# A change to a kernel

A Trainium2 kernel in Tile for eight cores. Each change is traced through the code before it is run; then its result is given, and at the end why.

## The kernel

This version passes the check below. Lines that stand in the diff are not repeated here, as marked.

~~~python
import numpy as np
import ml_dtypes
import concourse.bass as bass
from concourse import mybir
from concourse.libnrt import (
    PhysicalAddress,
    get_dma_mask_from_physical,
    logical_to_physical_core_id,
)
F32 = mybir.dt.float32
BF = mybir.dt.bfloat16
H = mybir.dt.float16
U32 = mybir.dt.uint32
ALU = mybir.AluOpType
ACTF = mybir.ActivationFunctionType
AX = mybir.AxisListType
# ... lines 17 to 55 stand in the diff
    me = arm.logical
    rank = me % 8
    dst = me - rank + (rank ^ 1)
    ps, pd = _phys(arm, me), _phys(arm, dst)
    return PhysicalAddress.from_phys(pd), get_dma_mask_from_physical(ps, pd)
def _phys(arm, logical):
    return logical_to_physical_core_id(logical, arm.node_id_4, trn_type="TRN2")
def kernel(tc, ins, outs):
    nc = tc.nc
    v, s, g, te, sy = nc.vector, nc.scalar, nc.gpsimd, nc.tensor, nc.sync
    tab_np, cst_np = _tables()
    tab_d = nc.inline_tensor(tab_np, name="tab_d")
    cst_d = nc.inline_tensor(cst_np, name="cst_d")
# ... lines 69 to 249 stand in the diff
            te.transpose(psg[:, c, :], gw[:, c * 128 : (c + 1) * 128], cst[0:12, 0:12])
        v.tensor_copy(gT[:], psg[:])
        psl = psB.tile([128, 2, 8], F32, name="psb")
        for c in range(4):
# ... lines 254 to 260 stand in the diff
        v.tensor_tensor(lg[:], psl[:, 0, :], t8[:], op=ALU.subtract)
        v.scalar_tensor_tensor(lg[:], lg[:], rs0[:], gb[:], op0=ALU.mult, op1=ALU.add)
        def top(lg):
            m8 = wk.tile([128, 8], F32, name="m8")
            i8 = wk.tile([128, 8], U32, name="i8")
            f8 = wk.tile([128, 8], F32, name="f8")
            v.max(m8[:], lg)
            v.max_index(i8[:], m8[:], lg)
            v.tensor_copy(f8[:], i8[:])
            return m8, f8
# ... lines 271 to 381 stand in the diff
        v.tensor_tensor(df[:, 0:1], m8[:, 1:2], m8[:, 0:1], op=ALU.subtract)
        s.activation(df[:, 1:2], df[:, 0:1], ACTF.Exp)
        v.tensor_scalar(df[:, 2:3], df[:, 1:2], 1.0, None, op0=ALU.add)
        v.reciprocal(df[:, 3:4], df[:, 2:3])
        g4 = wk.tile([128, 2, 4], F32, name="g4")
        v.tensor_scalar(df[:, 2:3], df[:, 3:4], 4.0, None, op0=ALU.mult)
        v.tensor_scalar(g4[:, 0, :], iota8[:, 0:4], f8[:, 1:2], df[:, 1:2], op0=ALU.is_equal, op1=ALU.mult)
        v.scalar_tensor_tensor(g4[:, 1, :], iota8[:, 0:4], f8[:, 0:1], g4[:, 0, :], op0=ALU.is_equal, op1=ALU.add)
# ... lines 390 to 408 stand in the diff
~~~

## The check

Each version is built for the chip and then run in the instruction-level simulator with its race detector on. The run must end, and the outputs must be finite and agree with the reference within bounds. A version can fail by a data race, a semaphore race, a deadlock, NaN or inf, wrong values, a read of memory that it has not written, or a refusal by the build. The simulator fills memory that was never written with NaN and refuses most reads of bytes that still belong to an earlier tile. Tile gives a tile its slot at its first write; tiles of one tag take their slots in the order in which the code first writes them, while other ready work may be reordered; a deadlock over slots is found when the kernel is built.

## Change 1, to the kernel above

~~~diff
--- before.py
+++ after.py
@@ -17,39 +17,38 @@
 NEG = -1.0e30
 EPS = 1e-5
 def input_shard_spec():
-    return {"L0_attn_x": (("core_a", "core_b"), None, None)}
+    return {
+        "L0_attn_x": (("core_a", "core_b"), None, None),
+        "L0_attn_wq": ("hbm", None),
+        "L0_attn_wk": ("hbm", None),
+        "L0_attn_wv": ("hbm", None),
+        "L1_attn_w_qkv": ("hbm", None),
+        "L1_attn_b_qkv": ("hbm",),
+    }
 def _tables():
-    pos = np.arange(256)
-    th = pos.astype(np.float32)
+    p = np.arange(128)
+    th = np.arange(256).astype(np.float32)
     inv = (1.0 / np.float32(1e6) ** (np.arange(0, 16, 2, dtype=np.float32) / np.float32(16))).astype(np.float32)
     fr = (th[:, None] * inv[None, :]).astype(np.float32)
     emb = np.concatenate([fr, fr], -1)
     c1, s1 = np.cos(emb), np.sin(emb)
     s1 = np.concatenate([-s1[:, :8], s1[:, 8:]], -1)
     c0, s0 = np.cos(th), np.sin(th)
-    tab = np.zeros((8, 128, 48), np.float32)
-    p = np.arange(128)
-    for pid in range(8):
-        h = pid & 1
-        own = np.arange(128) + 128 * h
-        oth = np.arange(128) + 128 * (1 - h)
-        t = tab[pid]
-        t[:, 0], t[:, 1], t[:, 2] = c0[own], s0[own], -s0[own]
-        t[:, 3], t[:, 4], t[:, 5] = c0[oth], s0[oth], -s0[oth]
-        t[:, 6] = NEG if h == 0 else 0.0
-        even = ((p % 32) < 16).astype(np.float32)
-        t[:, 7], t[:, 8] = 0.25 * even, 0.25 * (1 - even)
-        t[:, 9], t[:, 10] = even / 16, (1 - even) / 16
-        t[:, 11] = -0.5
-        t[:, 16:32] = c1[own]
-        t[:, 32:48] = s1[own]
-    tab = tab.reshape(8 * 128, 48)
+    tab = np.zeros((128, 80), np.float32)
+    even = ((p % 32) < 16).astype(np.float32)
+    for b in range(2):
+        r = p + 128 * b
+        tab[:, 3 * b], tab[:, 3 * b + 1], tab[:, 3 * b + 2] = c0[r], s0[r], -s0[r]
+        tab[:, 16 + 16 * b : 32 + 16 * b] = c1[r]
+        tab[:, 48 + 16 * b : 64 + 16 * b] = s1[r]
+    tab[:, 6], tab[:, 7] = 0.25 * even, 0.25 * (1 - even)
+    tab[:, 8], tab[:, 9] = even / 16, (1 - even) / 16
     cst = np.zeros((128, 648), np.float32)
     cst[:, 0:128] = np.eye(128)
     cst[:, 128:256] = np.where(p[None, :] > p[:, None], NEG, 0)
     cst[:, 256:384] = np.where(p[:, None] > p[None, :], NEG, 0)
-    cst[0::32, 384:640] = -1
-    cst[1::32, 512:640] = 1
+    cst[0::32, 384:512] = -1
+    cst[1::32, 512:640] = -1
     cst[:, 640:648] = np.arange(8)[None, :]
     return tab, cst.astype(ml_dtypes.bfloat16)
 def _pair_target(arm):
@@ -69,181 +68,250 @@
     x = ins["L0_attn_x"]
     out = outs[0]
     groups = [list(range(8))]
-    pid = sy.partition_id()
-    half = pid % 2
+    ENG = mybir.EngineType
     with (
         tc.sbuf_pool(name="one", bufs=1) as one,
         tc.sbuf_pool(name="wk", bufs=2) as wk,
-        tc.psum_pool(name="psA", bufs=2) as psA,
-        tc.psum_pool(name="psB", bufs=3) as psB,
+        tc.psum_pool(name="psA", bufs=5) as psA,
+        tc.psum_pool(name="psB", bufs=1) as psB,
+        tc.psum_pool(name="psO", bufs=1) as psO,
         tc.psum_pool(name="psY", bufs=1) as psY,
     ):
         xt = [one.tile([128, 512], BF, name=f"x{b}") for b in range(2)]
-        sy.dma_start(out=xt[0][:], in_=x[0, bass.ds(half * 128, 128), :])
-        sy.dma_start(out=xt[1][:], in_=x[0, bass.ds(128 - half * 128, 128), :])
-        tab = one.tile([128, 48], F32, name="tab")
-        sy.dma_start(out=tab[:], in_=tab_d[bass.ds(pid * 128, 128), :])
+        sy.dma_start(out=xt[0][:], in_=x[0, 0:128, :])
+        s.dma_start(out=xt[1][:], in_=x[0, 128:256, :])
         cst = one.tile([128, 648], BF, name="cst")
         s.dma_start(out=cst[:], in_=cst_d[:, :])
+        tab = one.tile([128, 80], F32, name="tab")
+        s.dma_start(out=tab[:], in_=tab_d[:, :])
         def wT(name, src, rows):
             t = one.tile([128, 4, rows], BF, name=name)
             sy.dma_start_transpose(out=t[:], in_=src)
             return t
-        wkT = wT("wkT", ins["L0_attn_wk"][:, :], 512)
-        wqT = wT("wqT", ins["L0_attn_wq"][:, :], 512)
-        wvT = wT("wvT", ins["L0_attn_wv"][:, :], 512)
-        xTo = wT("xTo", xt[0][:], 128)
+        wkT = wT("wkT", ins["L0_attn_wk"][:, :], 256)
+        wqT = wT("wqT", ins["L0_attn_wq"][:, :], 256)
+        wvT = wT("wvT", ins["L0_attn_wv"][:, :], 256)
+        half = sy.partition_id() % 2
+        xo_ = one.tile([128, 512], BF, name="xown")
+        sy.dma_start(out=xo_[:], in_=x[0, bass.ds(half * 128, 128), :])
+        xTo = wT("xTo", xo_[:], 128)
         ewT = [wT(f"ewT{e}", ins["L0_ffn_expert_w"][e, :, :], 512) for e in range(8)]
         woT = wT("woT", ins["L0_attn_wo"][:, :], 512)
-        wqkvT = wT("wqkvT", ins["L1_attn_w_qkv"][:, :], 768)
+        wqkvT = wT("wqkvT", ins["L1_attn_w_qkv"][:, :], 384)
         aT = wT("aT", ins["L1_ffn_A"][:, :, :].flatten_outer_dims(), 64)
+        wdT = wT("wdT", ins["L1_attn_w_dense"][:, :], 512)
         gw = one.tile([12, 512], BF, name="gw")
-        g.dma_start(out=gw[0:8, :], in_=ins["L0_ffn_gate_w"][:, :])
-        g.dma_start(out=gw[8:12, :], in_=ins["L1_ffn_router_w"][:, :])
         gb = one.tile([128, 8], BF, name="gb")
-        g.dma_start(out=gb[:], in_=ins["L0_ffn_gate_b"][:].unsqueeze(0).to_broadcast([128, 8]))
         eb = one.tile([8, 512], BF, name="eb")
-        g.dma_start(out=eb[:], in_=ins["L0_ffn_expert_b"][:, :])
-        bq = one.tile([1, 768], BF, name="bq")
-        g.dma_start(out=bq[:], in_=ins["L1_attn_b_qkv"][:].unsqueeze(0))
+        bq = one.tile([1, 384], BF, name="bq")
         bd = one.tile([1, 512], BF, name="bd")
-        g.dma_start(out=bd[:], in_=ins["L1_attn_b_dense"][:].unsqueeze(0))
         bn = one.tile([128, 4, 4, 16], BF, name="bn")
+        s.dma_start(out=gw[0:8, :], in_=ins["L0_ffn_gate_w"][:, :])
+        s.dma_start(out=gw[8:12, :], in_=ins["L1_ffn_router_w"][:, :])
+        s.dma_start(out=gb[:], in_=ins["L0_ffn_gate_b"][:].unsqueeze(0).to_broadcast([128, 8]))
+        s.dma_start(out=eb[:], in_=ins["L0_ffn_expert_b"][:, :])
+        sy.dma_start(out=bq[:], in_=ins["L1_attn_b_qkv"][:].unsqueeze(0))
+        sy.dma_start(out=bd[:], in_=ins["L1_attn_b_dense"][:].unsqueeze(0))
         for e in range(4):
-            g.dma_start(out=bn[:, :, e, :], in_=ins["L1_ffn_B"][e, :, :].rearrange("(o p) r -> p o r", p=128))
-        wdn = one.tile([128, 4, 512], BF, name="wdn")
-        s.dma_start(out=wdn[:], in_=ins["L1_attn_w_dense"][:, :].rearrange("(o p) c -> p o c", p=128))
+            sy.dma_start(out=bn[:, :, e, :], in_=ins["L1_ffn_B"][e, :, :].rearrange("(o p) r -> p o r", p=128))
         idb = cst[:, 0:128]
         triS, triT = cst[:, 128:256], cst[:, 256:384]
-        sel = cst[:, 384:640].rearrange("p (b k) -> p b k", b=2)
+        sel = cst[:, 384:640].rearrange("p (e k) -> p e k", e=2)
         idh = one.tile([128, 128], H, name="idh")
         v.tensor_copy(idh[:], idb)
-        iota8 = one.tile([128, 8], F32, name="iota8")
-        v.tensor_copy(iota8[:], cst[:, 640:648])
-        onesb = one.tile([128, 128], BF, name="onesb")
-        v.memset(onesb[:], 1.0)
-        onesz = one.tile([128, 2, 32], BF, name="onesz")
-        v.memset(onesz[:], 0.0)
-        v.memset(onesz[:, 0, 0:16], 1.0)
-        v.memset(onesz[:, 1, 16:32], 1.0)
-        om = tab[:, 6:7]
-        mpads = []
-        for i in range(2):
-            t = one.tile([128, 2, 4, 32], BF, name=f"mpad{i}")
-            g.memset(t[:], 0.0)
-            v.tensor_copy(t[:, :, :, 1], om.unsqueeze(2).to_broadcast([128, 2, 4]))
-            mpads.append(t)
+        mhalf = one.tile([128, 1], F32, name="mhalf")
+        v.memset(mhalf[:], -0.5)
         def layernorm(src, name):
             st = wk.tile([128, 6], F32, name="st")
             mv = one.tile([128, 2], F32, name="mv" + name)
             v.bn_stats(st[:], src)
             v.bn_aggr(mv[:], st[:])
+            rs = one.tile([128, 1], F32, name="rs" + name)
             ve = wk.tile([128, 1], F32, name="ve")
-            rs = one.tile([128, 1], F32, name="rs" + name)
             v.tensor_scalar(ve[:], mv[:, 1:2], EPS, None, op0=ALU.add)
-            g.tensor_tensor(rs[:], ve[:], tab[:, 11:12], op=ALU.pow)
+            g.tensor_tensor(rs[:], ve[:], mhalf[:], op=ALU.pow)
+            return mv, rs
+        def normed(src, mv, rs, name):
             xn = one.tile([128, 512], H, name="xn" + name)
             v.tensor_scalar(xn[:], src, mv[:, 0:1], rs[:], op0=ALU.subtract, op1=ALU.mult)
-            return xn, mv, rs
-        def transpose4(dst, src, ident, dt, copy):
-            ps = psB.tile([128, 4, 128], dt, name="psb")
+            return xn
+        def transpose4(dst, src, copy):
+            ps = psA.tile([128, 4, 128], H, name="psa")
             for c in range(4):
-                te.transpose(ps[:, c, :], src[:, c * 128 : (c + 1) * 128], ident)
+                te.transpose(ps[:, c, :], src[:, c * 128 : (c + 1) * 128], idh[:])
             copy(dst, ps[:])
         def vcopy(d, a):
             v.tensor_copy(d, a)
         def scopy(d, a):
             s.activation(d, a, ACTF.Copy)
+        ms = tc.manual_schedule(engines={ENG.PE})
+        ms.__enter__()
         xnT = one.tile([128, 4, 2, 128], H, name="xnT")
-        ln = []
+        stats = [layernorm(xt[b][:], f"0{b}") for b in range(2)]
         for b in range(2):
-            r = layernorm(xt[b][:], f"0{b}")
-            ln.append(r)
-            transpose4(xnT[:, :, b, :], r[0][:], idh[:], H, scopy)
-        def proj(w, b, cols=512):
-            ps = psB.tile([128, 512], F32, name="psb")
-            for c in range(4):
-                te.matmul(ps[:], lhsT=xnT[:, c, b, :], rhs=w[:, c, :], start=c == 0, stop=c == 3)
+            xn = normed(xt[b][:], *stats[b], f"0{b}")
+            transpose4(xnT[:, :, b, :], xn[:], scopy)
+        iota8 = one.tile([128, 8], F32, name="iota8")
+        g.tensor_copy(iota8[:], cst[:, 640:648])
+        onesb = one.tile([128, 128], BF, name="onesb")
+        g.memset(onesb[:], 1.0)
+        mpad = one.tile([128, 2, 2, 4, 32], BF, name="mpad")
+        g.memset(mpad[:], 0.0)
+        va0 = one.tile([128, 2, 16, 17], H, name="va0")
+        g.memset(va0[:, :, :, 16:17], 1.0)
+        va1 = one.tile([128, 2, 4, 17], H, name="va1")
+        g.memset(va1[:, :, :, 16:17], 1.0)
+        def proj(w):
+            ps = psA.tile([128, 2, 256], F32, name="psa")
+            for b in range(2):
+                for c in range(4):
+                    te.matmul(ps[:, b, :], lhsT=xnT[:, c, b, :], rhs=w[:, c, :], start=c == 0, stop=c == 3, skip_group_check=True)
             return ps
-        def rope0(ps, b):
-            a = wk.tile([128, 256, 2], F32, name="ra")
-            o = wk.tile([128, 256, 2], H, name="ro")
-            pv = ps[:].rearrange("p (n t) -> p n t", t=2)
-            s.activation(a[:], pv, ACTF.Copy, scale=tab[:, 3 * b : 3 * b + 1])
-            v.scalar_tensor_tensor(o[:, :, 0], pv[:, :, 1], tab[:, 3 * b + 2 : 3 * b + 3], a[:, :, 0], op0=ALU.mult, op1=ALU.add)
-            v.scalar_tensor_tensor(o[:, :, 1], pv[:, :, 0], tab[:, 3 * b + 1 : 3 * b + 2], a[:, :, 1], op0=ALU.mult, op1=ALU.add)
-            return o[:].rearrange("p n t -> p (n t)")
-        kT = one.tile([128, 4, 2, 128], H, name="kT0")
-        qz = one.tile([128, 4, 2, 128], H, name="qz0")
-        def make_qz(dst, src, mcol):
-            ps = psB.tile([128, 4, 128], H, name="psb")
-            for c in range(4):
-                te.transpose(ps[:, c, :], src[:, c * 128 : (c + 1) * 128], idh[:])
-            v.tensor_scalar(dst[:, :, 0, :], ps[:], tab[:, mcol : mcol + 1], None, op0=ALU.mult)
-            s.activation(dst[:, :, 1, :], ps[:], ACTF.Copy, scale=tab[:, mcol + 1 : mcol + 2])
-        for b in range(2):
-            kr = rope0(proj(wkT, b), b)
-            transpose4(kT[:, :, b, :], kr, idh[:], H, vcopy)
-        qr = rope0(proj(wqT, 0), 0)
-        make_qz(qz, qr, 7)
-        vz = []
-        for b in range(2):
-            t = one.tile([128, 16, 2, 32], H, name=f"vz0{b}")
-            g.memset(t[:], 0.0)
-            ps = proj(wvT, b)
-            pv = ps[:].rearrange("p (n e d) -> p n e d", e=2, d=16)
-            s.activation(t[:, :, 0, 0:16], pv[:, :, 0, :], ACTF.Copy)
-            v.tensor_copy(t[:, :, 1, 16:32], pv[:, :, 1, :])
-            vz.append(t)
-        def attention(name, qz, kt_of, vz_of):
-            ctxT = one.tile([128, 4, 128], H, name="ctxT" + name)
-            for j in range(4):
-                mp = mpads[j % 2]
-                for h in range(2):
-                    pS = psA.tile([128, 2, 2, 2, 128], F32, name="psa")
-                    for gi in range(2):
-                        gg = 2 * h + gi
-                        r = slice(32 * gg, 32 * gg + 32)
-                        te.matmul(pS[:, gi, :, 0, :], lhsT=idb, rhs=triS.unsqueeze(1).to_broadcast([128, 2, 128]), start=True, stop=False, skip_group_check=True)
-                        for e in range(2):
-                            te.matmul(pS[:, gi, e, :, :], lhsT=qz[r, j, e, :], rhs=kt_of(j)[r, :, :], start=False, stop=True, skip_group_check=True)
-                    mx = wk.tile([128, 2, 2, 2], F32, name="mx")
-                    v.tensor_reduce(mx[:], pS[:], axis=AX.X, op=ALU.max)
-                    v.scalar_tensor_tensor(
-                        mp[:, :, 2 * h : 2 * h + 2, 0].rearrange("p e g -> p g e"),
-                        mx[:, :, :, 1], om, mx[:, :, :, 0], op0=ALU.add, op1=ALU.max)
+        def rope0(ps, name):
+            o = one.tile([128, 2, 128, 2], H, name=name)
+            for b in range(2):
+                a = wk.tile([128, 128, 2], F32, name="ra")
+                pv = ps[:, b, :].rearrange("p (n t) -> p n t", t=2)
+                s.activation(a[:], pv, ACTF.Copy, scale=tab[:, 3 * b : 3 * b + 1])
+                v.scalar_tensor_tensor(o[:, b, :, 0], pv[:, :, 1], tab[:, 3 * b + 2 : 3 * b + 3], a[:, :, 0], op0=ALU.mult, op1=ALU.add)
+                v.scalar_tensor_tensor(o[:, b, :, 1], pv[:, :, 0], tab[:, 3 * b + 1 : 3 * b + 2], a[:, :, 1], op0=ALU.mult, op1=ALU.add)
+            return o[:].rearrange("p b n t -> p b (n t)")
+        def make_kT(src, name):
+            ps = psA.tile([128, 2, 2, 128], H, name="psa")
+            for b in range(2):
+                for j in range(2):
+                    te.transpose(ps[:, j, b, :], src[:, b, j * 128 : (j + 1) * 128], idh[:])
+            kT = one.tile([128, 2, 2, 128], H, name=name)
+            scopy(kT[:], ps[:])
+            return kT
+        def make_qz(src, mcol, name):
+            ps = psA.tile([128, 2, 2, 128], H, name="psa")
+            for b in range(2):
+                for j in range(2):
+                    te.transpose(ps[:, j, b, :], src[:, b, j * 128 : (j + 1) * 128], idh[:])
+            qz = one.tile([128, 2, 2, 2, 128], H, name=name)
+            v.tensor_scalar(qz[:, :, 0, :, :], ps[:], tab[:, mcol : mcol + 1], None, op0=ALU.mult)
+            s.activation(qz[:, :, 1, :, :], ps[:], ACTF.Copy, scale=tab[:, mcol + 1 : mcol + 2])
+            return qz
+        psk = proj(wkT)
+        psq = proj(wqT)
+        kr = rope0(psk, "kr0")
+        psv = proj(wvT)
+        qr = rope0(psq, "qr0")
+        kT0 = make_kT(kr, "kT0")
+        qz0 = make_qz(qr, 6, "qz0")
+        scopy(va0[:, :, :, 0:16], psv[:].rearrange("p b (h d) -> p b h d", d=16))
+        def attention(name, kT, qz, va_of, fill):
+            ctx = one.tile([128, 2, 256], H, name="ctx" + name)
+            ctxT = one.tile([128, 2, 2, 128], H, name="ctxT" + name)
+            mT = one.tile([128, 2, 2, 128], BF, name="mT" + name)
+            rows = [slice(32 * i, 32 * i + 32) for i in range(4)]
+            pts = {}
+            def bank():
+                return psA.tile([128, 2, 2, 128], F32, name="psa")
+            def s_b0(gp):
+                ps = [bank(), bank()]
+                for p in range(2):
+                    te.matmul(ps[p][:].rearrange("a b c k -> a (b c) k"), lhsT=idb, rhs=triS.unsqueeze(1).to_broadcast([128, 4, 128]), start=True, stop=False, skip_group_check=True)
+                for j in range(2):
+                    for e in range(2):
+                        for p in range(2):
+                            r = rows[2 * gp + p]
+                            te.matmul(ps[p][:, j, e, :], lhsT=qz[r, j, e, 0, :], rhs=kT[r, j, 0, :], start=False, stop=True, skip_group_check=True)
+                for p in range(2):
+                    v.tensor_reduce(mpad[:, :, 0, 2 * gp + p, 0:2], ps[p][:], axis=AX.X, op=ALU.max)
+            def s_b1(j, gp):
+                ps = [bank(), bank()]
+                for p in range(2):
+                    te.matmul(ps[p][:, :, 1, :], lhsT=idb, rhs=triS.unsqueeze(1).to_broadcast([128, 2, 128]), start=True, stop=False, skip_group_check=True)
+                for e in range(2):
+                    for p in range(2):
+                        r = rows[2 * gp + p]
+                        te.matmul(ps[p][:, e, :, :], lhsT=qz[r, j, e, 1, :], rhs=kT[r, j, :, :], start=False, stop=True, skip_group_check=True)
+                for p in range(2):
+                    v.tensor_reduce(mpad[:, j, 1, 2 * gp + p, 0:2], ps[p][:].rearrange("a e b k -> a e (b k)"), axis=AX.X, op=ALU.max)
+            def m_t(j):
                 pm = psB.tile([128, 2, 128], BF, name="psb")
+                for b in range(2):
+                    te.transpose(pm[:, b, :], mpad[:, j, b, :, :].rearrange("p g r -> p (g r)"), idb)
+                scopy(mT[:, j, :, :], pm[:])
+            def t_k1(gp):
+                ps = [bank(), bank()]
+                for p in range(2):
+                    te.matmul(ps[p][:].rearrange("a b c k -> a (b c) k"), lhsT=idb, rhs=triT.unsqueeze(1).to_broadcast([128, 4, 128]), start=True, stop=False, skip_group_check=True)
+                for j in range(2):
+                    for p in range(2):
+                        r = rows[2 * gp + p]
+                        te.matmul(ps[p][:, j, :, :], lhsT=kT[r, j, 1, :], rhs=qz[r, j, :, 1, :], start=False, stop=False, skip_group_check=True)
                 for e in range(2):
-                    te.transpose(pm[:, e, :], mp[:, e, :, :].rearrange("p g r -> p (g r)"), idb)
-                mT = wk.tile([128, 2, 128], BF, name="mT")
-                v.tensor_copy(mT[:], pm[:])
-                pO = psB.tile([128, 2, 128], F32, name="psb")
-                pts = []
-                for h in range(2):
-                    pT = psA.tile([128, 2, 2, 2, 128], F32, name="psa")
-                    for gi in range(2):
-                        gg = 2 * h + gi
-                        r = slice(32 * gg, 32 * gg + 32)
-                        te.matmul(pT[:, gi, 0, :, :], lhsT=idb, rhs=triT.unsqueeze(1).to_broadcast([128, 2, 128]), start=True, stop=False, skip_group_check=True)
-                        for bk in range(2):
-                            te.matmul(pT[:, gi, bk, :, :], lhsT=kt_of(j)[r, bk, :], rhs=qz[r, j, :, :], start=False, stop=False, skip_group_check=True)
-                            te.matmul(pT[:, gi, bk, :, :], lhsT=sel[r, bk, :], rhs=mT[r, :, :], start=False, stop=True, skip_group_check=True)
-                    pt = wk.tile([128, 2, 2, 2, 128], BF, name=f"pt{h}")
-                    s.activation(pt[:], pT[:], ACTF.Exp)
-                    pts.append(pt)
-                for w in range(2):
-                    for h in range(2):
-                        for gi in range(2):
-                            gg = 2 * h + gi
-                            r = slice(32 * gg, 32 * gg + 32)
-                            for i, (bk, e) in enumerate([(0, 0), (0, 1), (1, 0), (1, 1)]):
-                                lh = vz_of(bk, j, gg, e) if w == 0 else onesz[:, e, :]
-                                te.matmul(pO[r, w, :], lhsT=lh, rhs=pts[h][:, gi, bk, e, :], start=(i == 0 and w == 0), stop=i == 3, skip_group_check=True, tile_position=(0, 32 * gg))
-                rec = wk.tile([128, 128], F32, name="rec")
-                v.reciprocal(rec[:], pO[:, 1, :])
-                v.tensor_tensor(ctxT[:, j, :], pO[:, 0, :], rec[:], op=ALU.mult)
+                    for p in range(2):
+                        r = rows[2 * gp + p]
+                        te.matmul(ps[p][:, :, e, :], lhsT=sel[r, e, :], rhs=mT[r, :, 1, :], start=False, stop=True, skip_group_check=True)
+                for p in range(2):
+                    pt = wk.tile([128, 2, 2, 128], BF, name=f"pt1{2 * gp + p}")
+                    s.activation(pt[:], ps[p][:], ACTF.Exp)
+                    pts[1, 2 * gp + p] = pt
+            def t_k0(j, gp):
+                ps = [bank(), bank()]
+                for p in range(2):
+                    te.matmul(ps[p][:, :, 0, :], lhsT=idb, rhs=triT.unsqueeze(1).to_broadcast([128, 2, 128]), start=True, stop=False, skip_group_check=True)
+                for e in range(2):
+                    for p in range(2):
+                        r = rows[2 * gp + p]
+                        te.matmul(ps[p][:, e, :, :], lhsT=kT[r, j, 0, :], rhs=qz[r, j, e, :, :], start=False, stop=False, skip_group_check=True)
+                for e in range(2):
+                    for p in range(2):
+                        r = rows[2 * gp + p]
+                        te.matmul(ps[p][:, e, :, :], lhsT=sel[r, e, :], rhs=mT[r, j, :, :], start=False, stop=True, skip_group_check=True)
+                for p in range(2):
+                    gg = 2 * gp + p
+                    pt = wk.tile([128, 2, 2, 128], BF, name=f"pt0{gg}")
+                    s.activation(pt[:], ps[p][:], ACTF.Exp)
+                    pts[j, 0, gg] = pt
+            def pv(j):
+                po = psO.tile([128, 2, 8, 17], F32, name="pso")
+                for gg in range(4):
+                    for e in range(2):
+                        h = 2 * gg + e
+                        te.matmul(po[:, 0, h, :], lhsT=pts[j, 0, gg][:, e, 0, :], rhs=va_of(0, 8 * j + h), start=True, stop=True, skip_group_check=True)
+                        te.matmul(po[:, 1, h, :], lhsT=pts[j, 0, gg][:, e, 1, :], rhs=va_of(0, 8 * j + h), start=True, stop=False, skip_group_check=True)
+                        te.matmul(po[:, 1, h, :], lhsT=pts[1, gg][:, j, e, :], rhs=va_of(1, 8 * j + h), start=False, stop=True, skip_group_check=True)
+                rec = wk.tile([128, 2, 8], F32, name="rec")
+                v.reciprocal(rec[:], po[:, :, :, 16])
+                for b in range(2):
+                    v.tensor_tensor(ctx[:, b, j * 128 : (j + 1) * 128].rearrange("p (h d) -> p h d", d=16), po[:, b, :, 0:16], rec[:, b, :].unsqueeze(2).to_broadcast([128, 8, 16]), op=ALU.mult)
+            def ctx_t(j):
+                pc = psB.tile([128, 2, 128], H, name="psb")
+                for b in range(2):
+                    te.transpose(pc[:, b, :], ctx[:, b, j * 128 : (j + 1) * 128], idh[:])
+                scopy(ctxT[:, :, j, :], pc[:])
+            s_b0(0)
+            s_b0(1)
+            s_b1(0, 0)
+            s_b1(0, 1)
+            fill(2)
+            s_b1(1, 0)
+            m_t(0)
+            t_k0(0, 0)
+            fill(4)
+            s_b1(1, 1)
+            t_k0(0, 1)
+            fill(4)
+            m_t(1)
+            t_k1(0)
+            fill(4)
+            t_k1(1)
+            fill(4)
+            t_k0(1, 0)
+            pv(0)
+            fill(3)
+            t_k0(1, 1)
+            ctx_t(0)
+            fill(7)
+            pv(1)
+            fill(40)
+            ctx_t(1)
             return ctxT
-        ctx0 = attention("0", qz, lambda j: kT[:, j, :, :], lambda bk, j, gg, e: vz[bk][:, 4 * j + gg, e, :])
         gT = one.tile([128, 4, 12], BF, name="gT")
         psg = psB.tile([128, 4, 12], BF, name="psb")
         for c in range(4):
@@ -254,7 +322,7 @@
             te.matmul(psl[:, 0, :], lhsT=xTo[:, c, :], rhs=gT[:, c, 0:8], start=c == 0, stop=c == 3)
         for c in range(4):
             te.matmul(psl[:, 1, :], lhsT=onesb[:], rhs=gT[:, c, 0:8], start=c == 0, stop=c == 3)
-        mv0, rs0 = ln[0][1], ln[0][2]
+        mv0, rs0 = layernorm(xo_[:], "own")
         t8 = wk.tile([128, 8], F32, name="t8")
         v.tensor_scalar(t8[:], psl[:, 1, :], mv0[:, 0:1], None, op0=ALU.mult)
         lg = wk.tile([128, 8], F32, name="lg")
@@ -271,111 +339,84 @@
         _, f8 = top(lg[:])
         oh = one.tile([128, 8], BF, name="oh")
         v.tensor_scalar(oh[:], iota8[:], f8[:, 0:1], None, op0=ALU.is_equal)
-        pso = psB.tile([8, 128], BF, name="psb")
-        te.transpose(pso[:], oh[:], idb)
+        dg = one.tile([128, 8, 128], BF, name="dg")
+        g.tensor_tensor(dg[:], idb.unsqueeze(1).to_broadcast([128, 8, 128]), oh[:].unsqueeze(2).to_broadcast([128, 8, 128]), op=ALU.mult)
         ohT = one.tile([8, 128], BF, name="ohT")
-        v.tensor_copy(ohT[:], pso[:])
-        dg = one.tile([128, 8, 128], BF, name="dg")
-        v.tensor_tensor(dg[:], idb.unsqueeze(1).to_broadcast([128, 8, 128]), oh[:].unsqueeze(2).to_broadcast([128, 8, 128]), op=ALU.mult)
-        psd = psA.tile([128, 2, 4, 128], F32, name="psa")
-        for i in range(2):
-            te.matmul(psd[:, i, :, :], lhsT=onesb[:], rhs=dg[:, 4 * i : 4 * i + 4, :], start=True, stop=True)
         ohB = one.tile([128, 8, 128], H, name="ohB")
-        s.activation(ohB[:], psd[:].rearrange("p a b t -> p (a b) t"), ACTF.Copy)
         xe = one.tile([128, 8, 4, 128], H, name="xe")
-        for e in range(8):
-            g.tensor_tensor(xe[:, e, :, :], xnT[:, :, 0, :], ohB[:, e, :].unsqueeze(1).to_broadcast([128, 4, 128]), op=ALU.mult)
         psy = psY.tile([128, 512], F32, name="psy")
-        te.matmul(psy[:], lhsT=ohT[:], rhs=eb[:], start=True, stop=False)
-        for e in range(8):
-            for c in range(4):
-                te.matmul(psy[:], lhsT=xe[:, e, c, :], rhs=ewT[e][:, c, :], start=False, stop=(e == 7 and c == 3))
-        def gated(psy_ap, pss_ap, xin, xout, name):
+        hg = g.partition_id() % 2
+        def moe_steps():
+            pso = psB.tile([8, 128], BF, name="psb")
+            te.transpose(pso[:], oh[:], idb)
+            v.tensor_copy(ohT[:], pso[:])
+            for i in range(2):
+                psd = psB.tile([128, 4, 128], F32, name="psb")
+                te.matmul(psd[:], lhsT=onesb[:], rhs=dg[:, 4 * i : 4 * i + 4, :], start=True, stop=True)
+                scopy(ohB[:, 4 * i : 4 * i + 4, :], psd[:])
+                for e in range(4 * i, 4 * i + 4):
+                    g.tensor_tensor(xe[:, e, :, :].unsqueeze(2), xnT[:, :, bass.ds(hg, 1), :], ohB[:, e, :].unsqueeze(1).unsqueeze(1).to_broadcast([128, 4, 1, 128]), op=ALU.mult)
+                yield
+            te.matmul(psy[:], lhsT=ohT[:], rhs=eb[:], start=True, stop=False)
+            for e in range(8):
+                for c in range(4):
+                    te.matmul(psy[:], lhsT=xe[:, e, c, :], rhs=ewT[e][:, c, :], start=False, stop=(e == 7 and c == 3))
+                    yield
+        moe = moe_steps()
+        def fill(n):
+            for _ in range(n):
+                if next(moe, 0) == 0:
+                    break
+        cT0 = attention("0", kT0, qz0, lambda b, h: va0[:, b, h, :], fill)
+        def silu_u(ps, name):
             th = wk.tile([128, 512], F32, name="th")
-            s.activation(th[:], psy_ap, ACTF.Tanh, scale=0.5)
+            s.activation(th[:], ps, ACTF.Tanh, scale=0.5)
             u = wk.tile([128, 512], F32, name="u")
-            v.scalar_tensor_tensor(u[:], th[:], 1.0, psy_ap, op0=ALU.add, op1=ALU.mult)
-            w = wk.tile([128, 512], F32, name="w")
-            v.scalar_tensor_tensor(w[:], u[:], 0.5, pss_ap, op0=ALU.mult, op1=ALU.mult)
-            v.tensor_tensor(xout, w[:], xin, op=ALU.add)
-        pss = psB.tile([128, 512], F32, name="psb")
-        for c in range(4):
-            te.matmul(pss[:], lhsT=ctx0[:, c, :], rhs=woT[:, c, :], start=c == 0, stop=c == 3)
-        x1 = one.tile([128, 512], F32, name="x1")
-        gated(psy[:], pss[:], xt[0][:], x1[:], "0")
-        wdT = one.tile([128, 4, 512], BF, name="wdT")
-        wdp = one.tile([128, 4, 4, 8, 16], BF, name="wdp")
-        for j in range(4):
-            g.tensor_copy(wdp[:, :, j, :, :], wdn[:].rearrange("p o (k j d) -> p o k j d", j=4, d=16)[:, :, :, j, :])
-        for j in range(4):
-            ps = psB.tile([128, 512], BF, name="psb")
-            for ob in range(4):
-                src = wdp[:, ob, j, :, :].rearrange("p k d -> p (k d)")
-                te.transpose(ps[:, ob * 128 : (ob + 1) * 128], src, idb)
-            scopy(wdT[:, j, :], ps[:])
+            v.scalar_tensor_tensor(u[:], th[:], 1.0, ps, op0=ALU.add, op1=ALU.mult)
+            return u
+        u0 = silu_u(psy[:], "0")
+        cF = [one.tile([128, 4, 128], H, name=f"cF{i}") for i in range(2)]
+        xF = one.tile([128, 2, 4, 128], H, name="xF")
+        every = one.tile([128, 8, 512], BF, name="every")
+        g.tensor_copy(every[0:1, 0, 0:1], wdT[0:1, 0, 0:1])
+        g.tensor_copy(every[0:1, 0, 1:2], aT[0:1, 0, 0:1])
+        cc_cm = tc.collective(replica_groups=groups, shared_outs=[cF[0][:], cF[1][:], xF[:], every[:]], sems=4)
+        cc = cc_cm.__enter__()
+        def swap(k, dst_of, src_of, own_src_of):
+            sem = cc.sems[k]
+            for arm in tc.SwitchCoreId([ENG.Pool], n=512):
+                pa, mask = _pair_target(arm)
+                h = (arm.logical % 8) & 1
+                cc.remote_dma(dst_of(h), src_of(1 - h), remote_sem=sem, pid=pa.pnc, routing_id=pa.rid, dma_engine_mask=mask)
+                g.tensor_copy(dst_of(h), own_src_of(h))
+                cc.wait_inc(sem, bin(mask).count("1"), acquire=[dst_of(1 - h)])
+        swap(0, lambda h: cF[0][:, 2 * h : 2 * h + 2, :], lambda b: cT0[:, b, :, :], lambda b: cT0[:, b, :, :])
         psb_ = psB.tile([64, 512], BF, name="psb")
         for ob in range(4):
             te.transpose(psb_[:, ob * 128 : (ob + 1) * 128], bn[:, ob, :, :].rearrange("p e r -> p (e r)"), idb)
         bT = one.tile([64, 512], BF, name="bT")
         scopy(bT[:], psb_[:])
-        xn1, _, _ = layernorm(x1[:], "1")
+        pss = psA.tile([128, 512], F32, name="psa")
+        for c in range(4):
+            te.matmul(pss[:], lhsT=cF[0][:, c, :], rhs=woT[:, c, :], start=c == 0, stop=c == 3)
+        def gated(u, pss_ap, xin, xout):
+            w = wk.tile([128, 512], F32, name="w")
+            v.scalar_tensor_tensor(w[:], u[:], 0.5, pss_ap, op0=ALU.mult, op1=ALU.mult)
+            v.tensor_tensor(xout, w[:], xin, op=ALU.add)
+        x1 = one.tile([128, 512], F32, name="x1")
+        gated(u0, pss[:], xo_[:], x1[:])
+        mv1, rs1 = layernorm(x1[:], "1")
+        xn1 = normed(x1[:], mv1, rs1, "1")
         xn1T = one.tile([128, 4, 128], H, name="xn1T")
-        transpose4(xn1T[:], xn1[:], idh[:], H, vcopy)
-        wv4 = wqkvT[:].rearrange("p c (k m) -> p c k m", k=8)
-        bq4 = bq[:].rearrange("p (k m) -> p k m", k=8)
-        pskv = psB.tile([128, 8, 32], F32, name="psb")
-        for c in range(4):
-            te.matmul(pskv[:], lhsT=xn1T[:, c, :], rhs=wv4[:, c, :, 64:96], start=c == 0, stop=False)
-        te.matmul(pskv[:], lhsT=onesb[0:1, :], rhs=bq4[:, :, 64:96], start=False, stop=True)
-        psq = psB.tile([128, 8, 64], F32, name="psb")
-        for c in range(4):
-            te.matmul(psq[:], lhsT=xn1T[:, c, :], rhs=wv4[:, c, :, 0:64], start=c == 0, stop=False)
-        te.matmul(psq[:], lhsT=onesb[0:1, :], rhs=bq4[:, :, 0:64], start=False, stop=True)
-        kv = [one.tile([128, 2, 128], H, name=f"kv{i}") for i in range(2)]
-        c16, s16 = tab[:, 16:32], tab[:, 32:48]
-        def rope1(dst, src, n):
-            t1 = wk.tile([128, n, 16], H, name=f"r1_{n}")
-            t2 = wk.tile([128, n, 16], H, name=f"r2_{n}")
-            v.tensor_tensor(t1[:], src, c16.unsqueeze(1).to_broadcast([128, n, 16]), op=ALU.mult)
-            v.tensor_tensor(t2[:, :, 0:8], src[:, :, 8:16], s16[:, 0:8].unsqueeze(1).to_broadcast([128, n, 8]), op=ALU.mult)
-            v.tensor_tensor(t2[:, :, 8:16], src[:, :, 0:8], s16[:, 8:16].unsqueeze(1).to_broadcast([128, n, 8]), op=ALU.mult)
-            v.tensor_tensor(dst, t1[:], t2[:], op=ALU.add)
-        rope1(kv[0][:, 0, :].rearrange("p (k d) -> p k d", d=16), pskv[:, :, 0:16], 8)
-        s.activation(kv[0][:, 1, :].rearrange("p (k d) -> p k d", d=16), pskv[:, :, 16:32], ACTF.Copy)
-        every = one.tile([128, 8, 512], BF, name="every")
-        cc_cm = tc.collective(replica_groups=groups, shared_outs=[kv[1][:], every[:]], sems=2)
-        cc = cc_cm.__enter__()
-        if True:
-            for arm in tc.SwitchCoreId([mybir.EngineType.Pool], n=512):
-                pa, mask = _pair_target(arm)
-                cc.remote_dma(kv[1][:], kv[0][:], remote_sem=cc.sems[0], pid=pa.pnc, routing_id=pa.rid, dma_engine_mask=mask)
-                cc.wait_inc(cc.sems[0], bin(mask).count("1"), acquire=[kv[1][:]])
-        qr1 = one.tile([128, 4, 8, 16], H, name="qr1")
-        qtmp = one.tile([128, 32, 16], H, name="qtmp")
-        rope1(qtmp[:], psq[:].rearrange("p k (j d) -> p (k j) d", d=16), 32)
-        g.tensor_copy(qr1[:].rearrange("p j k d -> p k j d"), qtmp[:].rearrange("p (k j) d -> p k j d", j=4))
-        qz1 = one.tile([128, 4, 2, 128], H, name="qz1")
-        make_qz(qz1, qr1[:].rearrange("p j k d -> p (j k d)"), 9)
-        kT1 = one.tile([128, 2, 128], H, name="kT1")
-        vz1 = []
-        for b in range(2):
-            ps = psB.tile([128, 128], H, name="psb")
-            te.transpose(ps[:], kv[b][:, 0, :], idh[:])
-            v.tensor_copy(kT1[:, b, :], ps[:])
-            t = one.tile([128, 4, 2, 32], H, name=f"vz1{b}")
-            g.memset(t[:], 0.0)
-            vv = kv[b][:, 1, :].rearrange("p (n e d) -> p n e d", e=2, d=16)
-            g.tensor_copy(t[:, :, 0, 0:16], vv[:, :, 0, :])
-            g.tensor_copy(t[:, :, 1, 16:32], vv[:, :, 1, :])
-            vz1.append(t)
-        ctx1 = attention("1", qz1, lambda j: kT1[:], lambda bk, j, gg, e: vz1[bk][:, gg, e, :])
-        psr = psB.tile([128, 2, 64], F32, name="psb")
+        transpose4(xn1T[:], xn1[:], vcopy)
+        swap(1, lambda h: xF[:, h, :, :], lambda b: xn1T[:], lambda b: xn1T[:])
+        psr = psO.tile([128, 2, 64], F32, name="pso")
         for c in range(4):
             te.matmul(psr[:, 0, :], lhsT=xn1T[:, c, :], rhs=aT[:, c, :], start=c == 0, stop=c == 3)
         for c in range(4):
             te.matmul(psr[:, 1, 0:4], lhsT=xn1T[:, c, :], rhs=gT[:, c, 8:12], start=c == 0, stop=c == 3)
         lg4 = one.tile([128, 8], F32, name="lg4")
-        v.memset(lg4[:], -3.0e38)
+        g.memset(lg4[:], -3.0e38)
         v.tensor_copy(lg4[:, 0:4], psr[:, 1, 0:4])
         m8, f8 = top(lg4[:])
         df = wk.tile([128, 4], F32, name="df")
@@ -390,19 +431,56 @@
         v.tensor_scalar(g4[:, 0, :], g4[:, 1, :], df[:, 2:3], None, op0=ALU.mult)
         mid = wk.tile([128, 4, 16], BF, name="mid")
         v.tensor_tensor(mid[:], psr[:, 0, :].rearrange("p (e r) -> p e r", e=4), g4[:, 0, :].unsqueeze(2).to_broadcast([128, 4, 16]), op=ALU.mult)
-        psm = psB.tile([64, 128], BF, name="psb")
-        te.transpose(psm[:], mid[:].rearrange("p e r -> p (e r)"), idb)
         midT = wk.tile([64, 128], BF, name="midT")
-        v.tensor_copy(midT[:], psm[:])
+        def lora_steps():
+            psm = psB.tile([64, 128], BF, name="psb")
+            te.transpose(psm[:], mid[:].rearrange("p e r -> p (e r)"), idb)
+            v.tensor_copy(midT[:], psm[:])
+            yield
+            te.matmul(psd1[:], lhsT=midT[:], rhs=bT[:], start=True, stop=True)
+            yield
         psd1 = psY.tile([128, 512], F32, name="psy")
-        te.matmul(psd1[:], lhsT=midT[:], rhs=bT[:], start=True, stop=True)
-        pss1 = psB.tile([128, 512], F32, name="psb")
-        for c in range(4):
-            te.matmul(pss1[:], lhsT=ctx1[:, c, :], rhs=wdT[:, c, :], start=c == 0, stop=False)
-        te.matmul(pss1[:], lhsT=onesb[0:1, :], rhs=bd[:], start=False, stop=True)
+        kr1 = one.tile([128, 2, 256], H, name="kr1")
+        qr1 = one.tile([128, 2, 256], H, name="qr1")
+        pq = []
+        for b in range(2):
+            ps = psA.tile([128, 4, 6, 16], F32, name="psa")
+            pf = ps[:].rearrange("p k m d -> p (k m d)")
+            for c in range(4):
+                te.matmul(pf, lhsT=xF[:, b, c, :], rhs=wqkvT[:, c, :], start=c == 0, stop=False)
+            te.matmul(pf, lhsT=onesb[0:1, :], rhs=bq[:], start=False, stop=True)
+            pq.append(ps)
+        for b in range(2):
+            ps = pq[b]
+            c16, s16 = tab[:, 16 + 16 * b : 32 + 16 * b], tab[:, 48 + 16 * b : 64 + 16 * b]
+            def bc(a, n):
+                return a.unsqueeze(1).unsqueeze(1).to_broadcast([128, 4, 5, n])
+            t1 = wk.tile([128, 4, 5, 16], H, name="r1")
+            t2 = wk.tile([128, 4, 5, 16], H, name="r2")
+            v.tensor_tensor(t1[:], ps[:, :, 0:5, :], bc(c16, 16), op=ALU.mult)
+            v.tensor_tensor(t2[:, :, :, 0:8], ps[:, :, 0:5, 8:16], bc(s16[:, 0:8], 8), op=ALU.mult)
+            v.tensor_tensor(t2[:, :, :, 8:16], ps[:, :, 0:5, 0:8], bc(s16[:, 8:16], 8), op=ALU.mult)
+            v.tensor_tensor(qr1[:, b, :].rearrange("p (k i d) -> p k i d", k=4, d=16), t1[:, :, 0:4, :], t2[:, :, 0:4, :], op=ALU.add)
+            v.tensor_tensor(
+                kr1[:, b, :].rearrange("p (k i d) -> p k i d", k=4, d=16),
+                t1[:, :, 4:5, :].to_broadcast([128, 4, 4, 16]), t2[:, :, 4:5, :].to_broadcast([128, 4, 4, 16]), op=ALU.add)
+            s.activation(va1[:, b, :, 0:16], ps[:, :, 5, :], ACTF.Copy)
+        kT1 = make_kT(kr1, "kT1")
+        qz1 = make_qz(qr1, 8, "qz1")
+        lora = lora_steps()
+        def fill1(n):
+            next(lora, 0)
+        cT1 = attention("1", kT1, qz1, lambda b, h: va1[:, b, h // 4, :], fill1)
+        u1 = silu_u(psd1[:], "1")
+        swap(2, lambda h: cF[1][:, 2 * h : 2 * h + 2, :], lambda b: cT1[:, b, :, :], lambda b: cT1[:, b, :, :])
+        pss1 = psA.tile([128, 512], F32, name="psa")
+        te.matmul(pss1[:], lhsT=onesb[0:1, :], rhs=bd[:], start=True, stop=False)
+        for c in range(4):
+            te.matmul(pss1[:], lhsT=cF[1][:, c, :], rhs=wdT[:, c, :], start=False, stop=c == 3)
         xo = one.tile([128, 512], BF, name="xo")
-        gated(psd1[:], pss1[:], x1[:], xo[:], "1")
-        inc = cc.remote_dma_broadcast_einops(every[:], xo[:], remote_sem=cc.sems[1], repeat="R p f -> S p R f")
-        cc.wait_inc(cc.sems[1], inc, acquire=[every[:]])
+        gated(u1, pss1[:], x1[:], xo[:])
+        ms.__exit__(None, None, None)
+        inc = cc.remote_dma_broadcast_einops(every[:], xo[:], remote_sem=cc.sems[3], repeat="R p f -> S p R f")
+        cc.wait_inc(cc.sems[3], inc, acquire=[every[:]])
         cc_cm.__exit__(None, None, None)
         sy.dma_start(out=out[:, :, :].rearrange("b (h p) f -> p (b h) f", p=128), in_=every[:])
~~~

### Trace

1. The diff in order.
 - Shard spec: `wq`, `wk`, `wv`, `w_qkv` and `b_qkv` become split over "hbm".
 - `_tables`: one `[128, 80]` table for all cores; `sel` constants change.
 - Pools: psA 5, psB 1, psO 1, psY 1.
 - Loads: both x blocks absolute, plus `xown`; smaller weights; `wdT` by DMA transpose; small loads move from `g` to `s`/`sy`.
 - PE gets `tc.manual_schedule`.
 - Projections, rope, `make_kT`, `make_qz` and attention are rewritten for 16 heads over 256 queries.
 - MoE becomes a generator run by `fill`.
 - Three pair `swap`s on sems 0 to 2 use `cF` and `xF`; the final broadcast uses sem 3.
 - Layer 1 is computed for both blocks; LoRA becomes a generator.

2. PSUM space. 5 + 1 + 1 + 1 = 8 banks. psA tiles: `[128,2,256]` F32 = 2048 bytes, `[128,2,2,128]` F32 = 2048, the qkv tile 4·6·16·4 = 1536. psB's largest is `[128,4,128]` F32 = 2048. psO: 2·8·17·4 = 1088. All fit one bank each. Large SBUF items (`ewT` 32 KiB, pt tiles 16 KiB, `every` 8 KiB, `xe` 8 KiB, th/u/w 12 KiB) are far below the limit.

3. Does a fixed PE order with one psB slot make a cycle? Order: `psg`, `psl`, then in `fill(2)` `pso`, `psd` (i=0), `psd` (i=1), then `pm`. Each is emptied by a copy (`gT`, `lg`, `ohT`, `ohB`) that needs only earlier PE work: `dg` needs `oh`, made from `psl`. No reader waits on a later PE instruction. `psr` in psO is read by `lg4` and `mid`, neither needing attention 1's `pv`. psY: `psd1` follows `u0`'s read of `psy`. psA: psk, psq, psv hold three banks, kT and qz take the other two; `s_b0` then waits for the rope and copy readers, which are earlier. No cycle appears.

4. Generator count. Yields: 2 for the psd trips, then 32 for e, c. Fills before the last: 2+4+4+4+4+3+7 = 28; `fill(40)` takes the remaining 6 and then the default 0 breaks. A yield gives None, and `None == 0` is false, so no early stop. `psy` is complete before `silu_u`. For LoRA, the first `fill1` makes `midT`, the second the `psd1` matmul; attention calls it more than twice, and `psd1` is bound before.

5. Written-bits. `s_b1` masks only `ps[p][:, :, 1, :]` with start; may index 0 add onto old data? The Trainium skill's PSUM page says a first matmul clears bits over the whole bank and a later one overwrites where clear, so key block 0 is overwritten and block 1 accumulates. `t_k0` has the same shape for query block 0, after which `sel` adds over both. In `pv`, `po[:, 0, h, :]` starts and stops, then `po[:, 1, h, :]` starts, and its second half follows at once; the next h's start clears only bits of finished groups. Data stay.

6. Row tiles. The two p of a pair use different 32-row strips and write separate banks `ps[0]` and `ps[1]`. Within one bank after the full-row mask only one strip writes. No two disjoint row tiles meet in a bank.

7. Max and mask values. `mpad[:, j, b, g, e]` transposed puts row 32g+e in `mT`. `sel[r, 0]` is -1 at row 0 of each strip and `sel[r, 1]` -1 at row 1, so the product subtracts max of head e. The other 30 rows are zero by `g.memset(mpad[:], 0.0)`. `s_b0` fills b=0 for both j, `s_b1(j, gp)` fills b=1. `m_t(0)` comes after both `s_b1(0, *)`; `m_t(1)` after both `s_b1(1, *)`; `t_k1`, which reads both j, follows `m_t(1)`. `triS` masks key > query with queries on partitions and `triT` the transpose. Sound.

8. Head layout. Column 128j+32g+16e+d is head 8j+2g+e, as `h = 2*gg+e` uses. `pts[1, gg]` is indexed `[j, e]` and `pts[j, 0, gg]` `[e, qblock]`, both as written. pt0 tags need two live versions at j=0 and 1, and wk has 2. Column 16 of `va` is 1, written by memset, so `po[..., 16]` is the sum. Layer 1: 384 = 4·6·16, slots 0–3 q, 4 k, 5 v, matching the old 64/80/96 cut; `kr1` repeats k four times and `h // 4` picks v. The old `wdp` permutation mapped to order (k j d), which is now natural order, so plain `wdT` fits.

9. Table columns. rope0 uses 3b..3b+2 (0–5); `make_qz` 6,7 then 8,9 hold 0.25 and 1/16 masks; cos 16–47, sin 48–79. The old column -0.5 is replaced by `mhalf`. No stale index remains.

10. Operands. `xnT[:, :, bass.ds(hg, 1), :]` is `[128,4,1,128]`, output unsqueezed alike, all in SBUF for Pool. Vector ops take one PSUM tensor each: `u` (th, ps), `w` (u, pss), `ctx` (po, rec). Moved loads to HWDGE must not cast: the source dtypes are not printed, though x and the weights already went by HWDGE into BF tiles. A residual risk only.

11. Swap. Core h sends its heads' block 1-h into the peer's slot 2h:2h+2, copies block h into its own 2h:2h+2, and waits with acquire for 2(1-h). With h=0 local writes 0:2 and remote 2:4; no overlap. `cF[0]` then holds features in order for the own query block. `xF[:, h]` receives xn1T by absolute block, so layer 1's causal order is right. Each sem serves one transfer with one expected count, so counts cannot mix. All destinations are in `shared_outs`, never reused, so an early peer write hits nothing live. Sources `ctxT0`, `ctxT1`, `xn1T` are written once.

12. Do pair waits deadlock? Each core sends before waiting in every arm and all cores run the same order; Pool work needed for the send (xe, pow) precedes it by dependency. `every` touched from `wdT` and `aT` before the collective is overwritten entirely by the final broadcast; its local write precedes the collective's entry and `every` is listed there.

13. Does the shard agree with h? x is split by `core_a`, `core_b` and the old half was `pid % 2`, so the third axis "hbm" is naturally the low bit; `_pair_target` uses rank ^ 1. The mesh itself is not printed.

14. Weighing: no certain fault on any schedule. The riskiest new access is the remote write into `cF` beside the local Pool copy, closed by disjoint `2*h` slices and `acquire=[dst_of(1 - h)]`. Remaining doubt lies in the register-sliced Pool operand and in switch blocks under the PE manual schedule. The forecast is a pass.

Verdict before the run: it passes the check (chance of passing: 77 in 100).

### Result

The version passed the check.

## Why change 1 passed

A near version produced NaN or inf:

~~~text
concourse.bass_interp.WorkerFailure: Worker process crashed during simulation: 1 (exit code 1), 4 (exit code 1)
Worker 1 raised bass_rust.NonfiniteError: rec_573 has 1968 nonfinite elements, 12.01171875%
(The other workers' errors are in this exception's `raised`, and on stderr.)
~~~

From that version to this one:

~~~diff
--- before.py
+++ after.py
@@ -228,6 +228,5 @@
                     for p in range(2):
                         r = rows[2 * gp + p]
-                        te.matmul(ps[p][:, e, 0, :], lhsT=qz[r, j, e, 1, :], rhs=kT[r, j, 0, :], start=True, stop=True, skip_group_check=True)
-                        te.matmul(ps[p][:, e, 1, :], lhsT=qz[r, j, e, 1, :], rhs=kT[r, j, 1, :], start=False, stop=True, skip_group_check=True)
+                        te.matmul(ps[p][:, e, :, :], lhsT=qz[r, j, e, 1, :], rhs=kT[r, j, :, :], start=False, stop=True, skip_group_check=True)
                 for p in range(2):
                     v.tensor_reduce(mpad[:, j, 1, 2 * gp + p, 0:2], ps[p][:].rearrange("a e b k -> a e (b k)"), axis=AX.X, op=ALU.max)
@@ -260,6 +259,5 @@
                     for p in range(2):
                         r = rows[2 * gp + p]
-                        te.matmul(ps[p][:, e, 0, :], lhsT=kT[r, j, 0, :], rhs=qz[r, j, e, 0, :], start=False, stop=False, skip_group_check=True)
-                        te.matmul(ps[p][:, e, 1, :], lhsT=kT[r, j, 0, :], rhs=qz[r, j, e, 1, :], start=True, stop=False, skip_group_check=True)
+                        te.matmul(ps[p][:, e, :, :], lhsT=kT[r, j, 0, :], rhs=qz[r, j, e, :, :], start=False, stop=False, skip_group_check=True)
                 for e in range(2):
                     for p in range(2):
~~~

The place most easily broken is the written-bits in `s_b1` and `t_k0`, where one bank `ps[p]` holds a mask for one block only and scores for both heads. Here the only `start=True` is the mask matmul; scores and `sel` use `start=False`. The Trainium skill's PSUM page gives the deciding rule: a starting matmul clears the bits of the whole 2 KiB bank in the quadrants written, and a later one adds where the bit is set and overwrites where it is clear. So the masked block accumulates, the unmasked block is overwritten once, and `sel` adds everywhere.

The near version put `start=True` on a score matmul inside that open group. In `t_k0`, the start at `e=0` clears the mask's bits, so at `e=1` block 0 overwrites its mask; the start at `e=1` clears again. Then `sel` finds bits clear on both blocks of `e=0` and on block 0 of `e=1`, and replaces score by minus the maximum. In `s_b1` the mask is overwritten as well, so the maxima take in future keys.

The message names `rec_573`, the result of `v.reciprocal(rec[:], po[:, :, :, 16])`. Likely exponentials of minus a large maximum underflow, and the reciprocal of a zero sum is infinite; the message does not show those values. Its 12.01% implies 16384 elements, where `rec` has 2048; the read through `to_broadcast([128, 8, 16])` covers 16384.

On a chip. No chip run of this version is shown, and a pass in the simulator leaves that open.

The trace in hindsight. The forecast was right. Step 5 decided it: one start per score bank, "key block 0 is overwritten and block 1 accumulates". Step 14 nevertheless ranked the remote write as riskiest, not this.

Step 12 is false in placing a wait in the arm: `cc.wait_inc` executes no wait by default; it makes this core's later accesses of the `acquire` buffer wait for the count. The send still comes first, so the step's conclusion of no deadlock stands.

Step 8 has the old `wdp` permutation backwards: it took the natural column order (k j d) to (j k d). Dropping it is still right, because the layer 1 heads now stand in natural order.

The recounts hold: 8 banks, 34 yields, 28 fills plus 6.

Steps 10 and 13 rested on unprinted source dtypes and an unprinted mesh. The pass settles both for the checker, along with step 14's doubts about the register-sliced Pool operand and the switch blocks under the PE schedule.

To carry over. When a mask, scores and a correction accumulate in one PSUM bank, follow the written-bits through every matmul in issue order: a second `start=True` in that bank and quadrant drops earlier sums still to be added to, even at disjoint columns.
